# Cross-engine ordering in the layer-2 setup block: the small PE reductions in `pS2` and the DVE reads between them

A Trainium2 kernel in raw Bass, reviewed for correctness before it was run.

## The reference

~~~python
import numpy as np
import jax
import jax.numpy as jnp
def _softmax(x, axis=-1):
    return jax.nn.softmax(x, axis=axis)
def _gelu(x):
    return jax.nn.gelu(x, approximate=True)
def _silu(x):
    return jax.nn.silu(x)
def _sigmoid(x):
    return jax.nn.sigmoid(x)
def _layernorm(x, axis=-1, eps=1e-5):
    m = jnp.mean(x, axis=axis, keepdims=True)
    v = jnp.var(x, axis=axis, keepdims=True)
    return (x - m) / jnp.sqrt(v + eps)
def _scatter_add(tgt, idx, src, axis=0):
    return tgt.at[idx].add(src)
def _segment_sum(src, seg, n):
    return jax.ops.segment_sum(src, seg, n)
kernel_name = 'mk_conv_preact_d4_conv_nchw16_832dc0'
def setup_inputs(seed: int = 0):
    np.random.seed(seed)
    _w = jnp.asarray
    def _rec_inputs():
        import jax
        import jax.numpy as jnp
        _gk = jax.random.key(seed)
        x = -7.109e-05 + 0.9999 * jax.random.normal(jax.random.fold_in(_gk, 1), (8, 16, 512, 512), jnp.float32)
        return x
    x = _rec_inputs()
    def _L0_conv_setup():
        import jax, jax.numpy as jnp
        import numpy as np
        OUT_CHANNELS = 16
        IN_CHANNELS = 16
        EPS = 1e-08
        NEG_SLOPE = 0.1
        key = jax.random.key(seed)
        k1, _ = jax.random.split(key)
        x = jax.random.normal(k1, (16, IN_CHANNELS, 512, 512), dtype=jnp.float32)
        pattern = jnp.array([0, 1, 0, 0, 1, 0, 0, 1, 0, 0, 1, 0, 0, 1, 0, 0], dtype=jnp.float32)
        w = pattern - 0.01
        b = jnp.zeros((1,), dtype=jnp.float32)
        return {'x': x, 'w': w, 'b': b}
    _L0_conv_all = _L0_conv_setup()
    _L0_conv_in = {k: v for k, v in _L0_conv_all.items() if k in ('w', 'b', )}
    del _L0_conv_all
    def _L1_conv_setup():
        import jax, jax.numpy as jnp
        import numpy as np
        from jax import lax
        K = 3
        P = 1
        _CONV_PAD = K - 1 - P
        def _rconv(a, w):
            return lax.conv_general_dilated(a, w, window_strides=(1, 1), padding=[(_CONV_PAD, _CONV_PAD), (_CONV_PAD, _CONV_PAD)], dimension_numbers=('NCHW', 'OIHW', 'NCHW'))
        key = jax.random.key(seed)
        k1, k2, k3, k4, k5 = jax.random.split(key, 5)
        N, C_IN, C_OUT, H, W = (8, 16, 16, 512, 512)
        x = jax.random.normal(k1, (N, C_IN, H, W), dtype=jnp.float32)
        scale = 1.0 / np.sqrt(C_IN * K * K)
        w_real = jax.random.normal(k2, (C_IN, C_OUT, K, K), dtype=jnp.float32) * scale
        w_imag = jax.random.normal(k3, (C_IN, C_OUT, K, K), dtype=jnp.float32) * scale
        b_real = jax.random.normal(k4, (C_OUT,), dtype=jnp.float32) * scale
        b_imag = jax.random.normal(k5, (C_OUT,), dtype=jnp.float32) * scale
        return {'x': x, 'w_real': w_real, 'w_imag': w_imag, 'b_real': b_real, 'b_imag': b_imag}
    _L1_conv_all = _L1_conv_setup()
    _L1_conv_in = {k: v for k, v in _L1_conv_all.items() if k in ('w_real', 'w_imag', 'b_real', 'b_imag', )}
    del _L1_conv_all
    def _L2_conv_setup():
        import jax, jax.numpy as jnp
        from jax import lax
        import numpy as np
        ACTBIT = 8
        B, CIN, COUT, H, W, K = (32, 16, 16, 256, 256, 3)
        key = jax.random.key(seed)
        k1, k2, k3, k4 = jax.random.split(key, 4)
        x = jax.random.normal(k1, (B, CIN, H, W), dtype=jnp.float32)
        weight_int8 = jnp.round(jnp.clip(jax.random.normal(k2, (COUT, CIN, K, K)) * 40.0, -127.0, 127.0)).astype(jnp.float32)
        delta = jax.random.randint(k3, (COUT,), -8, -4).astype(jnp.float32)
        scale_weight = jnp.exp2(delta).astype(jnp.float32)
        bias = jax.random.normal(k4, (COUT,), dtype=jnp.float32)
        return {'x': x, 'weight_int8': weight_int8, 'scale_weight': scale_weight, 'bias': bias}
    _L2_conv_all = _L2_conv_setup()
    _L2_conv_in = {k: v for k, v in _L2_conv_all.items() if k in ('weight_int8', 'scale_weight', 'bias', )}
    del _L2_conv_all
    def _L3_conv_setup():
        import jax, jax.numpy as jnp
        import numpy as np
        K_SIZE = 3
        PAD = K_SIZE // 2
        def _diag_L(n, k):
            half = k // 2
            d = np.zeros(n, dtype=np.float32)
            d[:half] = 1.0
            d[n - half:] = 1.0
            if 2 * half < k:
                d[half] = 1.0
            return d
        def _circular_pad(w, H, W, k, p):
            w = jnp.roll(jnp.pad(jnp.flip(w, -1), ((0, 0), (0, 0), (0, 0), (0, W - k))), -p, axis=-1)
            w = jnp.roll(jnp.pad(jnp.flip(w, -2), ((0, 0), (0, 0), (0, H - k), (0, 0))), -p, axis=-2)
            return w
        key = jax.random.key(seed)
        kx, kw = jax.random.split(key)
        x = jax.random.normal(kx, (16, 16, 256, 256), dtype=jnp.float32)
        weight = jax.random.normal(kw, (16, 16, 3, 3), dtype=jnp.float32) * (2.0 / (16 * 9)) ** 0.5
        return {'x': x, 'weight': weight}
    _L3_conv_all = _L3_conv_setup()
    _L3_conv_in = {k: v for k, v in _L3_conv_all.items() if k in ('weight', )}
    del _L3_conv_all
    return {
        "x": x,
        "L0_conv_w": _L0_conv_in["w"],
        "L0_conv_b": _L0_conv_in["b"],
        "L1_conv_w_real": _L1_conv_in["w_real"],
        "L1_conv_w_imag": _L1_conv_in["w_imag"],
        "L1_conv_b_real": _L1_conv_in["b_real"],
        "L1_conv_b_imag": _L1_conv_in["b_imag"],
        "L2_conv_weight_int8": _L2_conv_in["weight_int8"],
        "L2_conv_scale_weight": _L2_conv_in["scale_weight"],
        "L2_conv_bias": _L2_conv_in["bias"],
        "L3_conv_weight": _L3_conv_in["weight"],
    }
def reference(x, L0_conv_w, L0_conv_b, L1_conv_w_real, L1_conv_w_imag, L1_conv_b_real, L1_conv_b_imag, L2_conv_weight_int8, L2_conv_scale_weight, L2_conv_bias, L3_conv_weight):
    import jax
    import jax.numpy as jnp
    def _L0_conv_ref(x, w, b):
        import jax, jax.numpy as jnp
        import numpy as np
        OUT_CHANNELS = 16
        IN_CHANNELS = 16
        EPS = 1e-08
        NEG_SLOPE = 0.1
        W2 = jnp.stack([jnp.roll(w, o) for o in range(OUT_CHANNELS)])
        y = jnp.einsum('bchw,oc->bohw', x, W2) + b[0]
        y = jnp.where(y >= 0, y, NEG_SLOPE * y)
        mn = jnp.min(y, axis=(2, 3), keepdims=True)
        mx = jnp.max(y, axis=(2, 3), keepdims=True)
        return (y - mn) / (mx - mn + EPS)
    def _L1_conv_ref(x, w_real, w_imag, b_real, b_imag):
        import jax, jax.numpy as jnp
        import numpy as np
        from jax import lax
        K = 3
        P = 1
        _CONV_PAD = K - 1 - P
        def _rconv(a, w):
            return lax.conv_general_dilated(a, w, window_strides=(1, 1), padding=[(_CONV_PAD, _CONV_PAD), (_CONV_PAD, _CONV_PAD)], dimension_numbers=('NCHW', 'OIHW', 'NCHW'))
        X = jnp.fft.rfftn(x, axes=(-2, -1), norm='backward')
        Xr, Xi = (jnp.real(X), jnp.imag(X))
        wr = jnp.transpose(jnp.flip(w_real, axis=(-2, -1)), (1, 0, 2, 3))
        wi = jnp.transpose(jnp.flip(w_imag, axis=(-2, -1)), (1, 0, 2, 3))
        Yr = _rconv(Xr, wr) - _rconv(Xi, wi) + b_real[:, None, None]
        Yi = _rconv(Xr, wi) + _rconv(Xi, wr) + b_imag[:, None, None]
        Y = lax.complex(Yr, Yi)
        return jnp.fft.irfftn(Y, axes=(-2, -1), norm='backward')
    def _L2_conv_ref(x, weight_int8, scale_weight, bias):
        import jax, jax.numpy as jnp
        from jax import lax
        import numpy as np
        ACTBIT = 8
        B, CIN, COUT, H, W, K = (32, 16, 16, 256, 256, 3)
        n = 2.0 ** (ACTBIT - 1) - 1.0
        x_cl = jnp.transpose(x, (0, 2, 3, 1))
        scale_input = jnp.max(jnp.abs(x_cl)) / 2.0 ** (ACTBIT - 1)
        x_q = jnp.round(jnp.clip(x_cl / scale_input, -n, n))
        w_hwio = jnp.transpose(weight_int8, (2, 3, 1, 0))
        acc = lax.conv_general_dilated(x_q, w_hwio, window_strides=(1, 1), padding=((1, 1), (1, 1)), dimension_numbers=('NHWC', 'HWIO', 'NHWC'))
        out = acc * (scale_input * scale_weight) + bias
        return jnp.transpose(out, (0, 3, 1, 2))
    def _L3_conv_ref(x, weight):
        import jax, jax.numpy as jnp
        import numpy as np
        K_SIZE = 3
        PAD = K_SIZE // 2
        def _diag_L(n, k):
            half = k // 2
            d = np.zeros(n, dtype=np.float32)
            d[:half] = 1.0
            d[n - half:] = 1.0
            if 2 * half < k:
                d[half] = 1.0
            return d
        def _circular_pad(w, H, W, k, p):
            w = jnp.roll(jnp.pad(jnp.flip(w, -1), ((0, 0), (0, 0), (0, 0), (0, W - k))), -p, axis=-1)
            w = jnp.roll(jnp.pad(jnp.flip(w, -2), ((0, 0), (0, 0), (0, H - k), (0, 0))), -p, axis=-2)
            return w
        B, Ci, H, W = x.shape
        k, p = (K_SIZE, PAD)
        w_pad = _circular_pad(weight, H, W, k, p)
        dL = jnp.asarray(np.outer(_diag_L(H, k), _diag_L(W, k)))
        Lw = jnp.fft.fft2(w_pad * dL)
        Kx = jnp.fft.ifft2(x, norm='ortho')
        z = jnp.einsum('oihw,bihw->bohw', Lw, Kx)
        y = jnp.fft.fft2(z, norm='ortho')
        return jnp.real(y).astype(x.dtype)
    def _gn(v, G=8, eps=1e-5):
        B_, C_, H_, W_ = v.shape
        g = v.reshape(B_, G, C_ // G, H_, W_)
        m = jnp.mean(g, axis=(2, 3, 4), keepdims=True)
        s = jnp.var(g, axis=(2, 3, 4), keepdims=True)
        return ((g - m) / jnp.sqrt(s + eps)).reshape(v.shape)
    def _ln_c(v, eps=1e-6):
        m = jnp.mean(v, axis=1, keepdims=True)
        s = jnp.var(v, axis=1, keepdims=True)
        return (v - m) / jnp.sqrt(s + eps)
    def _ln_t(v, eps=1e-5):
        m = jnp.mean(v, axis=-1, keepdims=True)
        s = jnp.var(v, axis=-1, keepdims=True)
        return (v - m) / jnp.sqrt(s + eps)
    def _to_tokens(v):
        B_, C_, H_, W_ = v.shape
        return v.reshape(B_, C_, H_ * W_).transpose(0, 2, 1)
    def _from_tokens(t, like):
        B_, C_, H_, W_ = like.shape
        return t.transpose(0, 2, 1).reshape(B_, C_, H_, W_)
    x = x + _L0_conv_ref(_gn(x), L0_conv_w, L0_conv_b)
    x = x + _L1_conv_ref(_gn(x), L1_conv_w_real, L1_conv_w_imag, L1_conv_b_real, L1_conv_b_imag)
    x = x + _L2_conv_ref(_gn(x), L2_conv_weight_int8, L2_conv_scale_weight, L2_conv_bias)
    x = x + _L3_conv_ref(_gn(x), L3_conv_weight)
    return x
_drawn_inputs = setup_inputs
def setup_inputs(seed=0):
    import zlib
    import numpy as np
    out = dict(_drawn_inputs(seed))
    spreads = {}
    factors = {'L1_conv_b_real': 186.525, 'L1_conv_b_imag': 200.0}
    for name, (base, spread) in spreads.items():
        noise = np.random.default_rng([zlib.crc32(name.encode()), seed]).standard_normal(out[name].shape)
        drawn = base * np.exp(spread * noise) if base else spread * noise
        out[name] = jnp.asarray(drawn.astype(out[name].dtype))
    for name, factor in factors.items():
        out[name] = (out[name] * factor).astype(out[name].dtype)
    return out
~~~

## The kernel before

This version failed with a data race:

~~~text
PsumBankConflict: PSUM bank conflict (core 0): PE WRITE(pS2) and the earlier DVE READ(pS2) both use PSUM bank 0, partitions 0-31, and nothing orders them: the earlier instruction is DVE instruction #6003 and engine PE is only synchronized with DVE instructions through #6002. Two engines may not access one 2048-byte PSUM bank within the same 32-partition quadrant at the same time, reads included and whether or not their bytes overlap (here partitions 0-127 on DVE and 0-127 on PE): the bank is one single-ported RAM per partition and the hardware does not arbitrate. On trn2 the NEFF runs to completion and NRT reports TRAINIUM_NC_ERROR_TYPE_PSUM_COLLISION (NRT_EXEC_COMPLETED_WITH_ERR, code 1004), a colliding read can return corrupted data and a colliding Activation or DVE write is mostly dropped; measured for every pairing of a PE write, an Activation read or write and a DVE read or write in one block, clean across quadrants and across banks. Order the two with a semaphore wait, or put them on different banks. (neuron-cc's scheduler fences such pairs, in a pass concourse does not run; Tile serializes the accesses to each PSUM bank.)
Prior Instruction I-18085 : DVE TensorCopy wait:S[setup2_from_pe]>=2 out=[dt.float32@qstep_set:[[2, 128], [1, 1]]] in=[dt.float32@pS2_set+256:[[512, 128], [1, 1]]]  update:S[dve_chain]++1
[cut]
~~~

Parts that the change does not touch are left out, as marked.

~~~python
import concourse.bass as bass
from concourse import mybir
from contextlib import ExitStack
import numpy as np
C, H, W = 16, 512, 512
BANDS = 8
J = H // BANDS
P = 128
ITEMS = J + 1
HALF = W // 2
NE = HALF // 2 + 1
NO = HALF // 2
XH = NO + NE + 1
HB = BANDS // 2
HP = P // 2
GB = 3 * HP
GW = 2 * 3 * GB
X_SCALE = 32.0
F_SCALE = 64.0
G_SCALE = 8.0
XH_SCALE = 1.0 / G_SCALE
Y_SCALE = 1.0
I_SCALE = 2.0 ** 14
EDGE_G = 2.0
EDGE_XH_SCALE = 2.0 ** -8
EDGE_Y_SCALE = EDGE_XH_SCALE * EDGE_G * G_SCALE
R_SCALE = 0.125
W_SCALE = 256.0
MAGIC = 1.5 * 2.0 ** 23
# ... lines 30 to 105 left out
def wait_alone(eng, sem, value, passed):
    eng.wait_ge(sem, value)
    eng.sem_inc(passed, 1)
def program(nc, x, w0, b0, w1r, w1i, b1r, b1i, w2, sw2, b2, w3, out):
    f32, f16 = mybir.dt.float32, mybir.dt.float16
    ALU = mybir.AluOpType
    ACT = mybir.ActivationFunctionType
    AX = mybir.AxisListType.X
    B = x.shape[0]
    consts = {k: nc.inline_tensor(v, name="c_" + k).ap() for k, v in tables().items()}
    gscr = nc.dram_tensor("row_weights", (ITEMS, P, GW), f16, kind="Internal").ap()
    x2s = nc.dram_tensor("after_layer1", (B, H, C, W), f32, kind="Internal").ap()
    ctx = ExitStack()
    with ctx:
        def sb(name, shape, dt=f32, c=ctx):
            return c.enter_context(nc.sbuf_tensor(name, shape, dt))
        def ps(name, shape, c=ctx):
            return c.enter_context(nc.psum_tensor(name, shape, f32))
        def sem(name, c=ctx):
            return c.enter_context(nc.semaphore(name))
        X = sb("X", [P, J, 2, HALF])
# ... lines 127 to 139 left out
        with ExitStack() as p1:
# ... lines 141 to 175 left out
            PAIRS = J // 2
# ... lines 177 to 199 left out
            def mixing_scales(link):
                link(nc.vector.tensor_copy(mean_x[:, 0:1], gm[:, 0:1]))
                link(nc.vector.tensor_scalar(mean_x[:, 1:2], gm[:, 0:1], -1.0, None, ALU.mult))
                link(nc.vector.tensor_scalar(mix0s[:, :], mix0[:, :], rstd[:, :], None, ALU.mult))
                nc.vector.sem_inc(small_in, 1)
            def mixing_bias(link, small_n):
                nc.vector.wait_ge(small_out, small_n + 1)
                link(nc.vector.tensor_tensor(bias_y[:, :], bias0[:, :], pS[:, 2:3], ALU.subtract))
                nc.vector.sem_inc(mix_ready, 1)
            def small(n, outs, lhsT, rhs):
                nc.tensor.wait_ge(small_in, n + 1)
# ... lines 211 to 220 left out
            with ExitStack() as p0:
# ... lines 222 to 273 left out
                with nc.Block() as block:
# ... lines 275 to 303 left out
                    def _(act):
# ... lines 305 to 312 left out
                        with act.Fori(0, J // 4) as g:
                            for k in range(2):
# ... lines 315 to 318 left out
                                m.then_inc(hi_ready, 1)
                        act.sem_inc(sum_x_done, 1)
                        act.sem_inc(sq_x_done, 1)
                        for p in range(PAIRS):
                            act.wait_ge(staged_0[p % 4], (p // 4 + 1) * 16)
# ... lines 324 to 333 left out
                        for k in range(4):
                            act.sem_inc(loaded[k], 16 * (J // 4))
                    @block.vector
                    def _(dve):
                        for k in range(2):
                            dve.sem_inc(stored[k], 16)
                        link = Chain(0)
                        dve.wait_ge(tables_in, n_tables)
# ... lines 342 to 353 left out
                        for k, src, sign in ((0, df_[:, 0], 1), (1, df_[:, 1], 1), (2, df_[:, 0], -1)):
                            put(ws, k, src, sign)
                        dve.sem_inc(masks_ready, 1)
                        flat = [v[:, :].rearrange("p a b o -> p (a b o)") for v in (base, wc, ws)]
                        def moments(j):
                            dve.wait_ge(image_in[j // 4], 16)
                            return nc.vector.bn_stats(stats_0[:, j], Xf[:, j])
                        LATE = 12
# ... lines 362 to 417 left out
                        link(nc.vector.tensor_tensor(gbuf[:, 0, 0, 3 * GB:GW], edgef[:, :], gbuf[:, 0, 0, 0:3 * GB], ALU.subtract))
                        dve.sem_inc(edge_ready, 1)
                        links[0] = link.n
                    @block.tensor
                    def _(pe):
                        pe.sem_inc(pair_free, 1)
                        small(0, pS[:, 0:2], gmean1[:, :], mv[:, :])
                        small(1, pS[:, 2:3], mix0[:, :], rm[:, :])
# ... lines 426 to 441 left out
            with ExitStack() as pm:
# ... lines 443 to 506 left out
                SMALL = 7
                BY_POOL = {0: 1, 1: 2, 3: 3}
                LAG = 12
                Z_CREDIT = 4
# ... lines 511 to 518 left out
                def _(sp):
                    for k in range(4):
                        sp.sem_inc(stored[k], 16)
                    def row_weights(b, u, k):
                        if isinstance(u, int) and u < 4:
# ... lines 524 to 619 left out
                def _(act):
# ... lines 621 to 694 left out
                    act.wait_ge(pads_ready, 1)
                    act.sem_inc(sq_done, 2)
                    act.sem_inc(added_pool, 3)
                    act.sem_inc(sq2_done, 4)
                    def image(b, more):
                        act.wait_ge(scale0_ready, b + 1)
# ... lines 701 to 725 left out
                    for b in range(max(B - 2, 0), B):
                        act.sem_inc(sum_x_done, PAIRS)
                        act.sem_inc(sq_x_done, PAIRS)
                        image(b, False)
                @block.tensor
                def _(pe):
                    pe.sem_inc(z_done, Z_CREDIT)
                    def next_pair(b, p):
                        for t in range(2):
# ... lines 735 to 856 left out
                def _(dve):
# ... lines 858 to 931 left out
                    N_IMAGE = 59
                    for b in range(B):
# ... lines 934 to 960 left out
                        link(nc.vector.tensor_tensor(k0e[:, :], k0[:, :], one_slot[:, :], ALU.mult))
                        dve.sem_inc(scale0_ready, 1)
                        for k in range(4):
                            x1_linear(b, 0, k)
# ... lines 965 to 979 left out
                        link(nc.vector.scalar_tensor_tensor(out=mv[:, 1:2], in0=var[:, 0:1], scalar=1.0 / (J * W), in1=part[:, 1:2],
                                                            op0=ALU.mult, op1=ALU.add))
                        dve.wait_ge(rows_ready, b + 1)
                        link(nc.vector.tensor_scalar(rows[:, 1:2], rows[:, 0:1], 1.0 / (H * W), None, ALU.mult))
                        nc.vector.scalar_tensor_tensor(out=rows[:, 1:2], in0=k0[:, :], scalar=0.5, in1=rows[:, 1:2],
                                                       op0=ALU.mult, op1=ALU.add).then_inc(small_in, 2)
                        variance(link, pS, n + 3, mean_x[:, 0:1])
                        scaled_mean(link, b * 3 + 1)
                        link(nc.vector.tensor_tensor(gm[:, 0:1], gm[:, 0:1], mean_x[:, 0:1], ALU.add))
                        link(nc.vector.tensor_copy(mean_1[:, 0:1], gm[:, 0:1]))
                        link(nc.vector.tensor_scalar(mean_1[:, 1:2], gm[:, 0:1], -1.0, None, ALU.mult))
                        link(nc.vector.tensor_tensor(gm[:, 0:1], gm[:, 0:1], k0[:, :], ALU.subtract))
                        link(nc.vector.tensor_tensor(rm[:, :], rstd[:, :], gm[:, 0:1], ALU.mult))
                        link(nc.vector.tensor_scalar(rs1[:, :], rstd[:, :], X_SCALE, None, ALU.mult))
                        link(nc.vector.tensor_scalar(bs1[:, :], rm[:, :], -X_SCALE, None, ALU.mult))
                        link(nc.vector.scalar_tensor_tensor(out=bse[:, :], in0=rm[:, :], scalar=-float(H), in1=plain_slot[:, :],
                                                            op0=ALU.mult, op1=ALU.mult))
                        dve.sem_inc(norm1_ready, 1)
                        for i in range(LAG + 1):
                            step(link, b, i, i % 2, lambda n, i=i: 0 <= i - n < ITEMS)
                            if i == 2:
                                wait_alone(dve, sum_x_done, (b + 1) * PAIRS + 1, passed)
                                link(nc.vector.tensor_reduce(mv[:, 0:1], sum_x[:, :], AX, ALU.add))
                                wait_alone(dve, sq_x_done, (b + 1) * PAIRS + 1, passed)
                                link(nc.vector.tensor_reduce(mv[:, 1:2], sq_x[:, :], AX, ALU.add))
                                nc.vector.tensor_scalar(mv[:, :], mv[:, :], 1.0 / (J * W), None, ALU.mult).then_inc(small_in, 1)
                            if i == 6:
                                variance(link, pS, n + 4)
                            if i == 8:
                                scaled_mean(link, b * 3 + 2)
                                mixing_scales(link)
                            if i == 11:
                                mixing_bias(link, n + 5)
                        step(link, b, LAG + 1, 1, lambda n: True, 0)
                        step(link, b, LAG + 2, 0, lambda n: True, 0)
                        step(link, b, LAG + 3, 1, lambda n: True, 1)
                        dve.sem_inc(passed, 1)
                        with dve.Fori(4, J // 4) as g:
                            for k in range(4):
                                step(None, b, g * 4 + k, k % 2, lambda n: True, g * 2 + (k + 1) // 2 - 7)
                        for i in range(J, J + 6):
                            step(None, b, i, i % 2, lambda n, i=i: 0 <= i - n < ITEMS, (i + 1) // 2 - 7)
                        pair_min(b, PAIRS - 4)
                        wait_alone(dve, tile_stats, (b + 1) * J, passed)
                        link(nc.vector.tensor_reduce(mv[:, 0:1], sum2[:, :], AX, ALU.add))
                        link(nc.vector.scalar_tensor_tensor(out=mv[:, 0:1], in0=mv[:, 0:1], scalar=1.0 / (J * W), in1=mean_1[:, 0:1],
                                                            op0=ALU.mult, op1=ALU.subtract))
                        wait_alone(dve, sq2_done, (b + 1) * J + 4, passed)
                        link(nc.vector.tensor_reduce(var[:, 0:1], sq2[:, :], AX, ALU.add))
                        nc.vector.tensor_scalar(mv[:, 1:2], var[:, 0:1], 1.0 / (J * W), None, ALU.mult).then_inc(small_in, 1)
                        variance(link, pT, n + 6)
                        scaled_mean(link, b * 3 + 3)
                        link(nc.vector.tensor_tensor(gm[:, 0:1], gm[:, 0:1], mean_1[:, 0:1], ALU.add))
                        extremes(link, tmax, tmin)
                        nc.vector.tensor_tensor(lk[:, 1:2], ext[:, 0:1], gm[:, 0:1], ALU.subtract)
                        link(nc.vector.tensor_tensor(lk[:, 0:1], gm[:, 0:1], lk[:, 0:1], ALU.subtract))
                        link(nc.vector.tensor_tensor(lk[:, 0:1], lk[:, 0:1], lk[:, 1:2], ALU.max))
                        nc.vector.tensor_copy(saved[:, b, 0:1], gm[:, 0:1])
                        nc.vector.tensor_copy(saved[:, b, 1:2], rstd[:, :])
                        link(nc.vector.tensor_tensor(saved[:, b, 2:3], lk[:, 0:1], rstd[:, :], ALU.mult))
                        for p in range(PAIRS - 3, PAIRS):
                            pair_max(b, p)
                            pair_min(b, p)
                        assert link.n == N_IMAGE, link.n
                    links[0] += B * N_IMAGE
        RING = 8
        DELAY = 12
        HALO3 = 6 * C + 2
        PADS2 = 3
        with ExitStack() as p2:
            gmean2 = sb("gmean2", [P, P], f32, p2)
            perm = sb("perm", [P, P], f32, p2)
            ones = sb("ones", [1, P], f32, p2)
            half_pow = sb("half_pow2", [P, 1], f32, p2)
            taps2 = sb("taps2", [P, 3, P], f16, p2)
            halo2 = sb("halo2", [96, P], f16, p2)
            taps3 = sb("taps3", [P, 3, 2, P], f16, p2)
            halo3 = sb("halo3", [HALO3, 3, P], f16, p2)
            bias2 = sb("bias2", [P, 1], f32, p2)
            wscale2 = sb("wscale2", [P, 1], f32, p2)
            oscale2 = sb("oscale2", [P, 1], f32, p2)
            per_chan = sb("per_chan", [P, B, 3], f32, p2)
            qscale = sb("qscale", [P, B], f32, p2)
            qbias = sb("qbias", [P, B], f32, p2)
            amax = sb("amax", [P, 2], f32, p2)
            arow = sb("arow", [1, 2], f32, p2)
            qstep = sb("qstep", [P, 2], f32, p2)
            pS = ps("pS2", [P, W], p2)
            with ExitStack() as p0:
                w2c = sb("w2c", [P, 3, 3, C], f32, p0)
                w3c = sb("w3c", [P, 3, 3, C], f32, p0)
                tapmask = sb("tapmask", [P, 3, BANDS], f32, p0)
                acc = sb("acc", [P, 3, P], f32, p0)
                tmp = sb("tmp", [P, 3, P], f32, p0)
                hs2 = sb("hs2", [96, P], f32, p0)
                hs3 = sb("hs3", [HALO3, 3, P], f32, p0)
                hs3h = sb("hs3h", [HALO3, 3, P], f16, p0)
                hi_rows = sb("hi_rows", [HALO3, 2], f32, p0)
                in_ = sem("setup2_in", p0)
                taps_in = sem("setup2_taps_in", p0)
                zeroed = sem("zeroed", p0)
                to_pe = sem("setup2_to_pe", p0)
                from_pe = sem("setup2_from_pe", p0)
                with nc.Block() as block:
                    @block.sync
                    def _(sp):
                        n = 0
                        def load(dst, src):
                            nonlocal n
                            n += 16
                            sp.dma_start(dst, src).then_inc(done, 16)
                        done = taps_in
                        load(perm[:, :], consts["perm"])
                        load(wscale2[:, :], sw2.rearrange("(c a) -> c a", a=1).unsqueeze(0).broadcast_to([BANDS, C, 1]))
                        load(tapmask[:, :, :], consts["tapmask"])
                        for dst, src in ((w2c, w2), (w3c, w3)):
                            load(dst[:, :].rearrange("p b a o -> p (b a o)"),
                                 src.rearrange("c b a o -> c (b a o)").unsqueeze(0).broadcast_to([BANDS, C, 144]))
                        done = in_
                        n = 0
                        sp.wait_ge(zeroed, 1)
                        load(hs2[0:3 * C, 0:C], w2[:, :, 0])
                        load(hs2[3 * C:6 * C, P - C:P], w2[:, :, 2])
                        for d in range(3):
                            load(hs3[0:3 * C, d, 0:C], w3[:, d, 0].unsqueeze(1).broadcast_to([C, 3, C]))
                            load(hs3[3 * C:6 * C, d, P - C:P], w3[:, d, 2].unsqueeze(1).broadcast_to([C, 3, C]))
                        load(hs3[6 * C:HALO3, 1], b2.rearrange("(a n) -> a n", a=1).unsqueeze(1).broadcast_to([2, BANDS, C]))
                        load(bias2[:, :], b2.rearrange("(c a) -> c a", a=1).unsqueeze(0).broadcast_to([BANDS, C, 1]))
                        load(gmean2[:, :], consts["gmean2"])
                        load(hi_rows[:, :], consts["hi_rows"])
                        sp.wait_ge(in_, n)
                    n_taps = 16 * 5
                    n_in = 16 * (9 + 3)
                    @block.vector
                    def _(dve):
                        link = Chain(links[0])
                        nc.vector.memset(hs2[:, :], 0.0)
                        nc.vector.memset(hs3[:, :, :], 0.0)
                        nc.vector.memset(ones[:, :], 1.0)
                        link(nc.vector.memset(half_pow[:, :], -0.5))
                        dve.sem_inc(zeroed, 1)
                        link(nc.vector.tensor_reduce(amax[:, 0:1], saved[:, :, 2], AX, ALU.max))
                        dve.sem_inc(to_pe, 1)
                        dve.wait_ge(from_pe, 1)
                        link(nc.vector.tensor_reduce(arow[:, 0:1], pS[0:1, 0:P], AX, ALU.max))
                        link(nc.vector.tensor_scalar(arow[:, 1:2], arow[:, 0:1], 2.0 ** -7, None, ALU.mult))
                        dve.sem_inc(to_pe, 1)
                        dve.wait_ge(from_pe, 2)
                        link(nc.vector.tensor_copy(qstep[:, 0:1], pS[:, 256:257]))
                        link(nc.vector.reciprocal(qstep[:, 1:2], qstep[:, 0:1]))
                        dve.wait_ge(taps_in, n_taps)
                        def over_taps(w, a):
                            return w[:, :, a].unsqueeze(2).broadcast_to([P, 3, BANDS, C])
                        def over_columns(a):
                            return tapmask[:, a].unsqueeze(1).unsqueeze(3).broadcast_to([P, 3, BANDS, C])
                        for w, hi, lo in ((w2c, taps2[:, :, :], None), (w3c, taps3[:, :, 0, :], taps3[:, :, 1, :])):
                            for a in range(3):
                                dst = acc if a == 0 else tmp
                                link(nc.vector.tensor_tensor(dst[:, :].rearrange("p d (s o) -> p d s o", o=C),
                                                             over_taps(w, a), over_columns(a), ALU.mult))
                                if a:
                                    link(nc.vector.tensor_tensor(acc[:, :], acc[:, :], tmp[:, :], ALU.add))
                            if lo is not None:
                                link(nc.vector.tensor_scalar(acc[:, :], acc[:, :], W_SCALE, None, ALU.mult))
                            link(nc.vector.tensor_copy(hi, acc[:, :]))
                            if lo is not None:
                                link(nc.vector.tensor_tensor(lo, acc[:, :], hi, ALU.subtract))
                        dve.wait_ge(from_pe, 3)
                        link(nc.vector.tensor_tensor(oscale2[:, :], wscale2[:, :], qstep[:, 0:1], ALU.mult))
                        link(nc.vector.tensor_copy(per_chan[:, :, :].rearrange("p b n -> p (b n)"), pS[:, 384:384 + 3 * B]))
                        link(nc.vector.tensor_scalar(qscale[:, :], per_chan[:, :, 1], qstep[:, 1:2], None, ALU.mult))
                        link(nc.vector.scalar_tensor_tensor(out=qbias[:, :], in0=per_chan[:, :, 0], scalar=-1.0, in1=qscale[:, :],
                                                            op0=ALU.mult, op1=ALU.mult))
                        dve.wait_ge(in_, n_in)
                        link(nc.vector.tensor_copy(halo2[:, :], hs2[:, :]))
                        link(nc.vector.tensor_scalar(hs3[:, :], hs3[:, :], W_SCALE, None, ALU.mult))
                        link(nc.vector.tensor_copy(hs3h[:, :], hs3[:, :]))
                        link(nc.vector.tensor_tensor(hs3[:, :], hs3[:, :], hs3h[:, :], ALU.subtract))
                        link(nc.vector.tensor_scalar(hs3[:, :], hs3[:, :], hi_rows[:, 1:2], None, ALU.mult))
                        link(nc.vector.scalar_tensor_tensor(out=halo3[:, :], in0=hs3h[:, :], scalar=hi_rows[:, 0:1],
                                                            in1=hs3[:, :], op0=ALU.mult, op1=ALU.add))
                        links[0] += link.n
                    @block.tensor
                    def _(pe):
                        pe.wait_ge(to_pe, 1)
                        nc.tensor.matmul(pS[0:1, 0:P], amax[:, 0:1], ident[:, :], start=True, stop=True).then_inc(from_pe, 1)
                        pe.wait_ge(to_pe, 2)
                        nc.tensor.matmul(pS[:, 256:257], ones[:, :], arow[:, 1:2], start=True, stop=True).then_inc(from_pe, 1)
                        pe.wait_ge(taps_in, n_taps)
                        nc.tensor.matmul(pS[:, 384:384 + 3 * B], perm[:, :], saved[:, :, :].rearrange("p b n -> p (b n)"),
                                         start=True, stop=True).then_inc(from_pe, 1)
            with ExitStack() as pm:
                scaled = sb("scaled", [P, 4, W], f32, pm)
                unused = sb("unused2", [P, 2, W], mybir.dt.bfloat16, pm)
                sum3 = sb("sum3", [P, J], f32, pm)
                sq3 = sb("sq3", [P, J], f32, pm)
                q = sb("q", [P, RING, W + 2], f16, pm)
                qhalo = sb("qhalo", [6 * C, RING, W + 2], f16, pm)
                zero = sb("zero", [3 * C, W], f16, pm)
                one_col = sb("one_col", [P, 1], f32, pm)
                xn = sb("xn3", [P, 2, W + 2], f32, pm)
                xs = sb("xs3", [P, 3, RING, W + 2], f16, pm)
                xhalo = sb("xhalo", [HALO3, RING, W + 2], f16, pm)
                wrap = sb("wrap", [3 * C, W + 2], f16, pm)
                result = sb("result", [P, 4, W], f32, pm)
                mv = sb("mv2", [P, 2], f32, pm)
                gm = sb("gm2", [P, 2], f32, pm)
                var = sb("var2", [P, 2], f32, pm)
                rstd = sb("rstd2", [P, 1], f32, pm)
                rs3 = sb("rs3", [P, 1], f32, pm)
                bs3 = sb("bs3", [P, 1], f32, pm)
                pC2 = ps("pC2", [P, 4, W], pm)
                pC3 = ps("pC3", [P, 2, W], pm)
                def s_(n):
                    return sem(n, pm)
                pads_ready = s_("pads2_ready")
                ones_ready = s_("ones2_ready")
                scaled_ready, clipped, q_ready, conv2_done, x3_ready, sq3_done = (
                    s_("scaled_ready"), s_("clipped"), s_("q_ready"), s_("conv2_done"), s_("x3_ready"), s_("sq3_done"))
                qhalo_in = [s_(f"qhalo_in{k}") for k in range(4)]
                stats_in, stats_out, var_ready, rstd_done, norm3_ready = (
                    s_("stats2_in"), s_("stats2_out"), s_("var2_ready"), s_("rstd2_done"), s_("norm3_ready"))
                xn_ready, pads3_ready, hi_ready, lo_ready, conv3_done, x4_ready = (
                    s_("xn3_ready"), s_("pads3_ready"), s_("hi3_ready"), s_("lo3_ready"), s_("conv3_done"), s_("x4_ready"))
                xhalo_in = [s_(f"xhalo_in{k}") for k in range(4)]
                wrap_in = s_("wrap_in")
                out_stored = [s_(f"out_stored{k}") for k in range(4)]
                loaded2 = [s_(f"loaded2_{k}") for k in range(2)]
                CONV2_CREDIT = RING - 1
                OUT_SCALE3 = 1.0 / (X_SCALE * W_SCALE)
                TURNS = DELAY + J + 7
                def live(n, lo, hi):
                    return not isinstance(n, int) or lo <= n < hi
                def turns(engine, step, first):
                    for t in range(first, 24):
                        step(t, t % RING, t // RING)
                    with engine.Fori(3, J // RING) as g:
                        for k in range(RING):
                            step(g * RING + k, k, g)
                    for t in range(J, TURNS):
                        step(t, t % RING, t // RING)
                block = pm.enter_context(nc.Block())
                @block.sync
                def _(sp):
                    for k in range(4):
                        sp.sem_inc(out_stored[k], 16)
                    def taps(rows, n):
                        return bass.AP(tensor=rows.tensor, offset=rows.offset, ap=[[RING * (W + 2), C], [1, 3], [1, n]])
                    def two(t, slot, n):
                        return t[:, slot:slot + 2].rearrange("p s w -> p (s w)")[:, 0:n]
                    def halos2(b, u, k):
                        w = u - 1
                        here, past = (k + 4) % RING, (k + 2) % RING
                        sp.wait_ge(q_ready, b * J + (J if isinstance(u, int) and u == J else u + 1))
                        if isinstance(u, int) and u == 0:
                            sp.dma_start(qhalo[0:3 * C, 0, 0:W], zero[:, :]).then_inc(qhalo_in[0], 16)
                            sp.dma_start(qhalo[0:3 * C, 1, 0:W], taps(q[P - C:P, 1, 0:W], W)).then_inc(qhalo_in[0], 16)
                        elif isinstance(u, int) and u == J:
                            sp.dma_start(qhalo[3 * C:6 * C, RING - 2, 0:W], taps(q[0:C, 0, 0:W], W)).then_inc(qhalo_in[3], 16)
                            sp.dma_start(qhalo[3 * C:6 * C, RING - 1, 0:W], zero[:, :]).then_inc(qhalo_in[3], 16)
                        else:
                            sp.dma_start(two(qhalo[3 * C:6 * C], past, 2 * W + 2), taps(q[0:C, here, 0:W], 2 * W + 2)).then_inc(qhalo_in[past // 2], 16)
                            sp.dma_start(two(qhalo[0:3 * C], here, 2 * W + 2), taps(q[P - C:P, here, 0:W], 2 * W + 2)).then_inc(qhalo_in[here // 2], 16)
                    def rows(p0, slot):
                        return xs[p0:p0 + C, :, slot:slot + 2].rearrange("c h s w -> c h (s w)")
                    def halos3(b, t, k):
                        src = (k - 1) % RING
                        sp.wait_ge(lo_ready, b * ITEMS + t)
                        sp.wait_ge(hi_ready, b * ITEMS + t)
                        if isinstance(t, int) and t == 1:
                            sp.dma_start(xhalo[0:3 * C, 1], xs[P - C:P, :, 1]).then_inc(xhalo_in[0], 16)
                            return
                        past = (k - 3) % RING
                        sp.dma_start(two(xhalo[3 * C:6 * C], past, 2 * W + 4), rows(0, src)).then_inc(xhalo_in[past // 2], 16)
                        if isinstance(t, int) and t == 3:
                            sp.dma_start(wrap[:, :], xs[0:C, :, 2]).then_inc(wrap_in, 16)
                        if isinstance(t, int) and t == J + 1:
                            sp.dma_start(xhalo[0:3 * C, 0], xs[P - C:P, :, 0]).then_inc(xhalo_in[0], 16)
                            sp.wait_ge(wrap_in, (b + 1) * 16)
                            sp.dma_start(xhalo[3 * C:6 * C, 0], wrap[:, :]).then_inc(xhalo_in[0], 16)
                        else:
                            sp.dma_start(two(xhalo[0:3 * C], src, 2 * W + 4), rows(P - C, src)).then_inc(xhalo_in[src // 2], 16)
                    def store(b, v, k):
                        tile, slot = v - 1, (k - 9) % 4
                        sp.wait_ge(x4_ready, b * J + v)
                        sp.dma_start(out[b].rearrange("c (j s) w -> j s c w", s=BANDS)[tile], result[:, slot]).then_inc(out_stored[slot], 16)
                    for k in range(2):
                        sp.sem_inc(loaded2[k], 16 * (J // 4))
                    def both(b, c3, c2):
                        def step(t, k, g):
                            if c2 and k % 2 == 0 and live(t, DELAY, DELAY + J + 1):
                                halos2(b + 1, t - DELAY, k)
                            if c3 and k % 2 == 1 and live(t, 1, J + 2):
                                halos3(b, t, k)
                            if c3 and live(t, 9, J + 9):
                                store(b, t - 8, k)
                        return step
                    turns(sp, both(-1, False, True), DELAY)
                    if B > 1:
                        with sp.Fori(0, B - 1) as b:
                            turns(sp, both(b, True, True), 0)
                    turns(sp, both(B - 1, True, False), 0)
                    for k in range(4):
                        sp.wait_ge(out_stored[k], (B * (J // 4) + 1) * 16)
                @block.gpsimd
                def _(pool):
                    nc.gpsimd.memset(q[:, :, 0:W + 2:W + 1], 0.0).then_inc(pads_ready, 1)
                    nc.gpsimd.memset(zero[:, :], 0.0).then_inc(pads_ready, 1)
                    nc.gpsimd.memset(one_col[:, :], 1.0).then_inc(pads_ready, 1)
                    nc.gpsimd.memset(xhalo[6 * C:HALO3], X_SCALE).then_inc(ones_ready, 1)
                    pool.wait_ge(pads_ready, PADS2)
                    def circular(b, i, k):
                        pool.wait_ge(xn_ready, b * ITEMS + i + 1)
                        nc.gpsimd.tensor_tensor(xn[:, k, 0:1], xn[:, k, W:W + 1], one_col[:, :], ALU.mult)
                        nc.gpsimd.tensor_tensor(xn[:, k, W + 1:W + 2], xn[:, k, 1:2], one_col[:, :],
                                                ALU.mult).then_inc(pads3_ready, 1)
                    with pool.Fori(0, B) as b:
                        pool.wait_ge(var_ready, b + 1)
                        nc.gpsimd.tensor_tensor(rstd[:, :], var[:, 1:2], half_pow[:, :], ALU.pow).then_inc(rstd_done, 1)
                        circular(b, 0, 0)
                        with pool.Fori(0, J // RING) as g:
                            for k in range(RING):
                                circular(b, g * RING + k + 1, (k + 1) % 2)
                @block.scalar
                def _(act):
                    def scale2(b, w, k, g):
                        if k % 2 == 0:
                            wait_alone(act, loaded2[k % 4 // 2], (b * (J // 4) + 2 * g - 3 + k // 4 + 1) * 16, passed)
                        if not (isinstance(w, int) and w < 4):
                            wait_alone(act, q_ready, b * J + w - 3, passed)
                        nc.scalar.activation(scaled[:, k % 4], Xf[:, w], ACT.Identity, bias=qbias[:, bass.ds(b, 1)],
                                             scale=qscale[:, bass.ds(b, 1)]).then_inc(scaled_ready, 1)
                    def square3(b, j, k):
                        act.wait_ge(sq3_done, b * J + j + 1)
                        act.wait_ge(x3_ready, b * J + j + 1)
                        nc.scalar.activation(unused[:, k % 2], Xf[:, j], ACT.Square, bias=bias2[:, :],
                                             accum_out=sq3[:, bass.ds(j, 1)]).then_inc(sq3_done, 1)
                    def normal(b, i, k):
                        if not (isinstance(i, int) and i < 2):
# ... lines 1319 to 1347 left out
                    act.wait_ge(pads_ready, PADS2)
                    act.sem_inc(sq3_done, 2)
                    turns(act, both(-1, False, True), DELAY)
                    if B > 1:
# ... lines 1352 to 1357 left out
                def _(pe):
                    pe.sem_inc(conv2_done, CONV2_CREDIT)
                    def conv2(b, w, k, g):
                        slot = (k - 1) % RING
# ... lines 1362 to 1406 left out
                def _(dve):
                    N_IMAGE = 7
# ... lines 1409 to 1445 left out
                    def stats(b):
# ... lines 1447 to 1462 left out
                        link(nc.vector.scalar_tensor_tensor(out=bs3[:, :], in0=rs3[:, :], scalar=-1.0, in1=gm[:, 0:1],
                                                            op0=ALU.mult, op1=ALU.mult))
                        dve.sem_inc(norm3_ready, 1)
                        assert link.n == N_IMAGE, link.n
                    dve.wait_ge(pads_ready, PADS2)
# ... lines 1468 to 1474 left out
_INS = ["x", "w0", "b0", "w1r", "w1i", "b1r", "b1i", "w2", "sw2", "b2", "w3"]
# ... lines 1476 to 1492 left out
def kernel(**inputs):
# ... lines 1494 to 1499 left out
    for name in _INS:
        a = np.ascontiguousarray(given[name])
        arrays[f"in_{name}_dram"] = a
        args.append(nc.dram_tensor(f"in_{name}_dram", a.shape, _mybir.dt.from_np(a.dtype), kind="ExternalInput").ap())
    o = nc.dram_tensor("out_0_dram", given["x"].shape, _mybir.dt.float32, kind="ExternalOutput").ap()
# ... lines 1505 to 1508 left out
~~~

## The change

Before the layer-2 main loop, a setup block derives the activation quantisation step, the per-channel scales and the convolution taps. PE runs three tiny matmuls into one PSUM tensor `pS`: a transpose of the maxima, a broadcast of the step, and a product of `perm` with the saved statistics. DVE consumes each result in turn. The change adds a third `to_pe` signal from DVE after it has taken the step out of PSUM, and PE waits for that signal before its third matmul, so accesses to the shared bank follow one another.

~~~diff
--- before.py
+++ after.py
@@ -1126,8 +1126,9 @@
                         dve.sem_inc(to_pe, 1)
                         dve.wait_ge(from_pe, 2)
                         link(nc.vector.tensor_copy(qstep[:, 0:1], pS[:, 256:257]))
                         link(nc.vector.reciprocal(qstep[:, 1:2], qstep[:, 0:1]))
+                        dve.sem_inc(to_pe, 1)
                         dve.wait_ge(taps_in, n_taps)
                         def over_taps(w, a):
                             return w[:, :, a].unsqueeze(2).broadcast_to([P, 3, BANDS, C])
                         def over_columns(a):
@@ -1164,8 +1165,9 @@
                         pe.wait_ge(to_pe, 1)
                         nc.tensor.matmul(pS[0:1, 0:P], amax[:, 0:1], ident[:, :], start=True, stop=True).then_inc(from_pe, 1)
                         pe.wait_ge(to_pe, 2)
                         nc.tensor.matmul(pS[:, 256:257], ones[:, :], arow[:, 1:2], start=True, stop=True).then_inc(from_pe, 1)
+                        pe.wait_ge(to_pe, 3)
                         pe.wait_ge(taps_in, n_taps)
                         nc.tensor.matmul(pS[:, 384:384 + 3 * B], perm[:, :], saved[:, :, :].rearrange("p b n -> p (b n)"),
                                          start=True, stop=True).then_inc(from_pe, 1)
             with ExitStack() as pm:
~~~

## The check

The check is the build for the chip, then a run in the instruction-level simulator with its race detector on. The run must end, and the outputs must be finite and agree with the reference within bounds. The ways it can end:

A. it passes
B. a data race: two accesses to the same memory (SBUF, PSUM or DRAM) that nothing orders, a PSUM bank conflict among them
C. a semaphore race: a wait that different increments can meet, or an increment or clear that is not ordered with a wait and can change what the wait sees
D. deadlock or hang: instructions wait on each other for ever, whether the build finds the cycle, the simulator stops, or the run times out
E. NaN or inf turns up in an output or on the way
F. wrong values: finite, but they differ from the reference by more than the check allows
G. a read of memory that was never written or still holds another tile's data, or an access out of bounds
H. the build refuses the kernel: no space, an operand or instruction that the hardware rules do not allow, or a check of the builder such as low-precision accumulation
I. the chip stops the program with an error

## The review, before the run

**The reported conflict.** `pS2` is `[P, W]` fp32, which is 512 × 4 = 2048 bytes per partition and so exactly one bank. The column ranges 0:128, 256:257 and 384:384+3B therefore share that bank. The Trainium skill's PSUM page says engines must be kept apart by bank and quadrant, and that disjoint columns do not help.

All bank users in the setup block, in order:
- Matmul 1 writes `pS[0:1, 0:P]` after `to_pe >= 1`. DVE reads it after `from_pe >= 1`.
- Matmul 2 writes column 256 after `to_pe >= 2`. That increment follows the linked reduce and the linked scale into `arow`.
- DVE copies column 256 into `qstep` after `from_pe >= 2`. This is #6003 in the report.
- Matmul 3 now sits behind `pe.wait_ge(to_pe, 3)`.
- DVE reads `pS[:, 384:384 + 3 * B]` after `from_pe >= 3`.

**Does the third increment cover the copy?** It is placed after `link(nc.vector.reciprocal(...))`, which itself consumes the copy's output. `Chain` is not shown. If it waits after each instruction, both are finished. If it waits before the next one, the reciprocal could only start once the copy was done. Either way the PSUM read is over. The old report also shows `link(...)` then `dve.sem_inc(to_pe, 1)` working as a release: PE was synchronised through #6002, everything before the copy.

**Counts.** `to_pe` is incremented three times, only by DVE, and waited for at 1, 2 and 3, only by PE. `from_pe` is incremented three times, only by PE, and waited for at 1, 2 and 3 by DVE. No wait can be met by a different increment. Raw `sem_inc` does not advance `link.n`, so `links[0]` is unchanged.

**Deadlock.** DVE signals `to_pe` before it waits on `taps_in` or `from_pe >= 3`. The five tap loads on SP wait for nothing. PE needs `to_pe` 3 and `taps_in` 80, and neither depends on matmul 3. There is no cycle.

**DMA totals.** The tap loads are `perm`, `wscale2`, `tapmask`, `w2c` and `w3c`: 5 × 16 = 80. The second group is 2 + 6 + 1 + 3 = 12, matching `16 * (9 + 3)`. The loads into `hs2` and `hs3` wait for `zeroed`, which follows the memsets.

**Accumulation bits.** Each matmul is a complete group with `start=True, stop=True`. Clearing the bank's bits leaves data alone, and column 256 has been read by then anyway.

**Later use of PSUM.** `pS2`, `pC2` and `pC3` take 1 + 4 + 2 = 7 of 8 banks. Each `pC2` or `pC3` slot fills one bank, so the bank rule there matches the ordinary rule for reusing a slot.

**Layer-2 main loop, visible parts.**
- `halos2`: tile u lies in `q` slot (u+1)%8, so `q_ready >= b*J + u + 1` covers both rows that the DMA reads.
- `taps` reads 2W+2 elements plus an offset of up to 2, exactly two rows of W+2.
- `square3`: the credit of 2 with the wait for j+1 protects the two `unused` slots.
- `store`: tile t−9 uses slot (t−9)%4, and the final wait equals 16 stores per slot per image plus the initial credit.
- `scale2`: the `loaded2` targets start at 16 and step by 16 for each four tiles.

**Numerics.** The change alters no arithmetic. The scale is max/128 as in the reference, and the fp32 transpose and broadcast matmuls suit it.

**Least trust.** The bodies of `conv2`, conv3, `stats` and the layer-2 DVE step are not shown. The earlier run stopped in this setup block, so it says nothing about the main loop that follows. A second unordered pair or a value error could first appear there. In the visible waits no such place was found.

Chances: A 0.66, B 0.14, C 0.04, D 0.04, E 0.01, F 0.07, G 0.02, H 0.01, I 0.01.

Forecast: A.

## The result

The version failed with a data race.

~~~text
RaceCondition: Serialization hazard (Pool instruction with Q7 core 6 writing SBUF partitions 96-111 then Pool instruction with Q7 core 0 writing SBUF partitions 96-111): the earlier instruction is Pool instruction #3601 and engine Pool is only synchronized with Pool instructions through #3598 when the current instruction issues; two Q7 cores both reading, or both writing, the same 16 SBUF partitions at the same time can corrupt data and hang the Pool engine (seen on trn2 hardware). Make the Pool engine wait for the earlier instruction's completion before it issues the current one.
Earlier instruction:
I-18995 :  PL Memset out=[dt.float32@one_col_set:[[1, 128], [1, 1]]] mode=Const constant=1065353216  update:S[pads2_ready]++1
Current instruction:
I-18996 :  PL Memset out=[dt.float16@xhalo_set+394752:[[4112, 2], [1, 4112]]] mode=Const constant=20480  update:S[ones2_ready]++1
~~~

## The repair

A later version passed the same check. Against the failing version:

~~~diff
--- before.py
+++ after.py
@@ -1282,20 +1282,21 @@
                             turns(sp, both(b, True, True), 0)
                     turns(sp, both(B - 1, True, False), 0)
                     for k in range(4):
                         sp.wait_ge(out_stored[k], (B * (J // 4) + 1) * 16)
                 @block.gpsimd
                 def _(pool):
                     nc.gpsimd.memset(q[:, :, 0:W + 2:W + 1], 0.0).then_inc(pads_ready, 1)
                     nc.gpsimd.memset(zero[:, :], 0.0).then_inc(pads_ready, 1)
                     nc.gpsimd.memset(one_col[:, :], 1.0).then_inc(pads_ready, 1)
+                    pool.wait_ge(pads_ready, PADS2)
                     nc.gpsimd.memset(xhalo[6 * C:HALO3], X_SCALE).then_inc(ones_ready, 1)
-                    pool.wait_ge(pads_ready, PADS2)
+                    pool.wait_ge(ones_ready, 1)
                     def circular(b, i, k):
                         pool.wait_ge(xn_ready, b * ITEMS + i + 1)
                         nc.gpsimd.tensor_tensor(xn[:, k, 0:1], xn[:, k, W:W + 1], one_col[:, :], ALU.mult)
                         nc.gpsimd.tensor_tensor(xn[:, k, W + 1:W + 2], xn[:, k, 1:2], one_col[:, :],
                                                 ALU.mult).then_inc(pads3_ready, 1)
                     with pool.Fori(0, B) as b:
                         pool.wait_ge(var_ready, b + 1)
                         nc.gpsimd.tensor_tensor(rstd[:, :], var[:, 1:2], half_pow[:, :], ALU.pow).then_inc(rstd_done, 1)
                         circular(b, 0, 0)
~~~

## Why

The change did what it set out to do. The `PsumBankConflict` on `pS2` is gone, and the later passing version keeps its two lines. The run then stopped in the layer-2 main block, at Pool code that the change never touched:

`nc.gpsimd.memset(one_col[:, :], 1.0).then_inc(pads_ready, 1)`
`nc.gpsimd.memset(xhalo[6 * C:HALO3], X_SCALE).then_inc(ones_ready, 1)`
`pool.wait_ge(pads_ready, PADS2)`

**The two instructions.** `one_col` is `[P, 1]`, so its memset covers partitions 0 to 127. By 16 partitions per Q7 core, partitions 96–111 fall to core 6. `xhalo` is `[HALO3, RING, W + 2]`, and with `C` = 16 the slice `6 * C:HALO3` is partitions 96 and 97. The message's offset agrees: 96 × 8 × 514 = 394752. The message gives this second instruction's share to core 0, so the tool counts the cores from the instruction's start partition, 96.

**Why they race.** The bytes do not overlap and the tensors are different. The hazard is two cores writing one group of 16 partitions at once. The Trainium skill's GPSIMD Engine Reference states that Pool instructions in a row are no barrier between cores: a core that has finished its share starts the next instruction while others still work. Core 0 can therefore begin the `xhalo` memset while core 6 is still in `one_col`.

**The numbers.** The message calls the `one_col` memset #3601 and says Pool is synchronised only through #3598. Counting back in the code, `zero` is #3600 and `q` is #3599, so none of the three memsets had been waited for. Pool's wait that covers them stands one line too late, after the `xhalo` memset. The `q` memset also covers partitions 96–111, so it was unordered in the same way. `zero` has 48 partitions and does not reach that far. The first three memsets all start at partition 0, so each group stays with one core.

**The repair.** Moving `pool.wait_ge(pads_ready, PADS2)` above the `xhalo` memset removes the reported pair. `PADS2` is 3 and three memsets increment `pads_ready`, so the `xhalo` memset issues only after all of them have completed on every core. This is a cure: it is the completion wait that the message asks for.

The added `pool.wait_ge(ones_ready, 1)` orders the other side. Later Pool instructions, such as the `rstd` power with `half_pow[:, :]` and the `tensor_tensor` pair in `circular`, cover 128 partitions from 0. There core 6 serves 96–111, where core 0 has just written. The old wait on `pads_ready` did not cover the `xhalo` memset, whose increment goes to `ones_ready`. The semaphore has one increment there and the wait is for 1, so it is satisfied.

The `to_pe` lines of the change have nothing to do with this fault.

**Not settled.** The moved wait alone was not run. Pool's next instruction already follows `pool.wait_ge(var_ready, b + 1)`, and whether that wait already implies completion of the `xhalo` memset depends on lines left out. So the second wait may be strictly needed or only a safeguard.

## On a chip

The tool message says that this overlap can corrupt data and hang the Pool engine, and that it was seen on trn2 hardware, so harm on a chip is possible. The skill's GPSIMD page supports the missing order between the cores, but the count of cores from an instruction's start partition, and the harm of two cores writing one group of partitions, rest on the message alone. No chip run of this kernel is shown.

## The review in hindsight

The tracing of the setup block was right: the third `to_pe` signal does order the copy and the third matmul. The review also noted correctly that the earlier run said nothing about the main loop and that "A second unordered pair or a value error could first appear there."

The step that went wrong is the list under "Layer-2 main loop, visible parts". It covers `halos2`, `taps`, `square3`, `store` and `scale2`, and it leaves out the `@block.gpsimd` block, which is printed in full. The statement "In the visible waits no such place was found" therefore rested on an incomplete pass, and the least trust went to unprinted bodies. Pool's program order was left unexamined as an ordering.

Three things in the code pointed at the place before any run. The `xhalo` memset starts at partition 96 while its predecessors start at 0. Pool's only wait for those predecessors comes after it. That wait is on `pads_ready`, which the `xhalo` memset does not increment. With the rule that Pool instructions in a row do not order the Q7 cores, this was a candidate for B. That the cores are counted from the start partition, and that writes to different bytes of one group can still clash, was stated by the message after the run.

## What to carry to other kernels

When a run stops at its first race, read every engine's block after that point again, those the fix does not touch included. On GpSimd, do not take program order as a barrier: list the start partition of each instruction in a row. Where it shifts, a different Q7 core may serve the same 16 partitions, and where it does and both instructions read, or both write, those partitions, a completion wait or an explicit drain is needed between the two even if the tensors differ. An unchanged start partition does not by itself clear a pair: two accesses to the same bytes, at least one of them a write, that nothing orders need the wait too. Check that the wait stands before the shifted instruction, and that what follows it waits on the semaphore it increments.
